# A change to a kernel

A Trainium2 kernel in Tile for eight cores. Each change is traced through the code before it is run; then its result is given, and at the end why.

## The inputs

From the reference program:

~~~python
kernel_name = 'mk_seq_postln_d1_jaxref_r8_e239b9'
~~~

The reference program's inputs, by name, type and shape, before any split over the cores:

~~~text
L0_attn_x: bfloat16 [4, 1024, 128]
L0_attn_W_attn: bfloat16 [384, 128]
L0_attn_b_attn: bfloat16 [384]
L0_attn_W_proj: bfloat16 [128, 128]
L0_attn_b_proj: bfloat16 [128]
L0_ffn_Wr: bfloat16 [128, 8]
L0_ffn_br: bfloat16 [8]
L0_ffn_W1: bfloat16 [8, 128, 512]
L0_ffn_b1: bfloat16 [8, 512]
L0_ffn_W2: bfloat16 [8, 512, 128]
L0_ffn_b2: bfloat16 [8, 128]
~~~

## The kernel

This version passes the check below. Lines that stand in the diff are not repeated here, as marked.

~~~python
import math
from contextlib import ExitStack
import ml_dtypes
import numpy as np
import concourse.bass as bass
import concourse.tile as tile
from concourse import mybir
from concourse.kernels.custom_comms.operand import get_peer_info
from concourse.libnrt import ArmIdentity
F32 = mybir.dt.float32
BF16 = mybir.dt.bfloat16
ALU = mybir.AluOpType
ACTF = mybir.ActivationFunctionType
ENG = mybir.EngineType
PSUM = bass.MemoryType.PSUM
T, C, NH, HD, E, H = 1024, 128, 16, 8, 8, 512
NM = 4
NKB = 8
def input_shard_spec():
    return {"L0_attn_x": (("core_a", "core_b"), None, None)}
def _tables():
    theta = 1.0 / 10000.0 ** (2.0 * np.arange(HD // 2, dtype=np.float32) / HD)
    seq = np.arange(1, T + 1, dtype=np.float32)
    ang = np.einsum("n,d->nd", seq, theta).astype(np.float32)
    ang = np.concatenate([ang, ang], axis=-1)
    f = (np.cos(ang) + np.sin(ang)).astype(np.float32)
    fk = np.tile(f.T, (NH, 1))
    fq = np.stack([fk[:, j::2] for j in range(2)])
    k = np.arange(128)[:, None]
    i = np.arange(64)[None, :]
    tri = np.stack([(2 * i + j >= k) for j in range(2)]).astype(np.float32)
    rmask = np.zeros((128, 4), np.float32)
    for p in range(128):
        rmask[p, (p // HD) % 4] = 1.0
    return (np.ascontiguousarray(fk), np.ascontiguousarray(fq), tri, rmask,
            np.eye(128, dtype=np.float32))
def phys_of_rank(arm, r):
    base = arm.logical - arm.logical % 8
    for k in range(128):
        a = ArmIdentity(k, n=128)
        if a.logical == base + r:
            return a.pa
# ... lines 43 to 48 stand in the diff
    out = outs[0]
    fk_np, fq_np, tri_np, rmask_np, id_np = _tables()
    fk_d = nc.inline_tensor(fk_np, name="fk_tab")
    tri_d = nc.inline_tensor(tri_np.astype(ml_dtypes.bfloat16), name="tri_tab")
    rmask_d = nc.inline_tensor(rmask_np, name="rmask_tab")
    id_d = nc.inline_tensor(id_np, name="id_tab")
    jv = nc.sync.snap(nc.sync.partition_id() & 1)
    with ExitStack() as ctx:
        P = lambda name, bufs=1, **kw: ctx.enter_context(tc.tile_pool(name=name, bufs=bufs, **kw))
        cst = P("cst")
# ... lines 59 to 67 stand in the diff
        wa = C1([128, 3, C], BF16, "wa")
        xq = C1([128, NM, C], BF16, "xq")
        idf = C1([128, 128], F32, "idf")
        fk = C1([128, T], F32, "fk")
        tri = C1([128, 64], BF16, "tri")
        ba = C1([128, 3], BF16, "ba")
        rmask = C1([128, 4], F32, "rmask")
        bv = C1([128, C], BF16, "bv")
        bp = C1([128, C], BF16, "bp")
        wp = C1([128, C], BF16, "wp")
        wr = C1([128, E], BF16, "wr")
        wr0 = C1([128, E], BF16, "wr0")
        w1 = C1([128, E, H], BF16, "w1")
        w1r = C1([128, E, H], BF16, "w1r")
        w2 = C1([128, E, 4, C], BF16, "w2")
        b2p = C1([128, C], BF16, "b2p")
        xv = x_in.rearrange("(m p two) c -> two p m c", two=2, p=128)
        nc.sync.dma_start(out=xk[:, 0:2, :], in_=x_in[0:256, :].rearrange("(k p) c -> p k c", p=128))
        nc.scalar.dma_start(out=wa[:], in_=ins["L0_attn_W_attn"].rearrange("(s o) c -> o s c", s=3))
        nc.sync.dma_start(out=fk[:, 0:256], in_=fk_d[:, 0:256])
        nc.sync.dma_start(out=tri[:], in_=tri_d[bass.ds(jv, 1)].squeeze(0))
        nc.sync.dma_start(out=xk[:, 2:8, :], in_=x_in[256:1024, :].rearrange("(k p) c -> p k c", p=128))
# ... lines 90 to 99 stand in the diff
        kTg = C1([128, 4, T], BF16, "kTg")
        vx = C1([128, NKB, NH, HD + 1], BF16, "vx")
        pd = [C1([128, NH, 128], BF16, f"pd{i}") for i in range(2)]
        x1b = [C1([128, C], BF16, f"x1b{m}") for m in range(NM)]
        x1T = [C1([128, C], F32, f"x1T{m}") for m in range(NM)]
        gT = [C1([128, 128], BF16, f"gT{m}") for m in range(NM)]
        mhalf = C1([128, 1], F32, "mhalf")
        eps = C1([128, 1], F32, "eps")
        land = C1([128, NM, 8, C], BF16, "land")
        nc.vector.memset(zz[:], 0.0)
        for g in range(4):
            nc.vector.memset(kTg[:, g, 0:256], 0.0)
        nc.vector.memset(pd[0][:], 0.0)
        nc.vector.memset(vx[:, 0:2], 1.0)
        nc.gpsimd.memset(idb[:], 1.0)
        nc.gpsimd.affine_select(idb[:], idb[:], [[-1, 128]], ALU.is_equal, 0.0, base=0, channel_multiplier=1)
        with nc.allow_non_contiguous_dma("small bias columns"):
            nc.gpsimd.dma_start(out=ba[:], in_=ins["L0_attn_b_attn"].rearrange("(s o) -> o s", s=3))
        nc.gpsimd.dma_start(out=rmask[:], in_=rmask_d[:, :])
        nc.gpsimd.dma_start(out=bv[:], in_=ins["L0_attn_b_attn"][256:384].partition_broadcast(128))
        for g in range(4):
            nc.gpsimd.memset(kTg[:, g, 256:512], 0.0)
        nc.gpsimd.memset(vx[:, 2:4], 1.0)
        nc.gpsimd.dma_start(out=bp[:], in_=ins["L0_attn_b_proj"][:].partition_broadcast(128))
        nc.gpsimd.dma_start(out=wr[0:127], in_=ins["L0_ffn_Wr"][0:127, :])
        nc.gpsimd.dma_start(out=wr0[:], in_=ins["L0_ffn_Wr"][127, :].partition_broadcast(128))
        nc.gpsimd.dma_start(out=wr[127:128], in_=ins["L0_ffn_br"][:].rearrange("(o e) -> o e", o=1))
        for g in range(4):
            nc.gpsimd.memset(kTg[:, g, 512:1024], 0.0)
        nc.gpsimd.memset(vx[:, 4:8], 1.0)
        nc.gpsimd.memset(b2p[:], 0.0)
        nc.gpsimd.dma_start(out=b2p[0:8, :], in_=ins["L0_ffn_b2"][:, :])
        for t in x1b + x1T:
            nc.gpsimd.memset(t[:], 1.0)
        for t in gT:
            nc.gpsimd.memset(t[:], 0.0)
        nc.gpsimd.memset(mhalf[:], -0.5)
        nc.gpsimd.memset(eps[:], 1e-5)
        nc.gpsimd.memset(pd[1][:], 0.0)
        nc.gpsimd.memset(land[:], 0.0)
        baf = C1([128, 3], F32, "baf")
        wrf = C1([128, E], F32, "wrf")
        wT = C1([128, 3, C], BF16, "wT")
        wpT = C1([128, C], BF16, "wpT")
        xkT = C1([128, T], BF16, "xkT")
        kT = C1([128, T], BF16, "kT")
        qT = C1([128, 512], BF16, "qT")
# ... lines 147 to 432 stand in the diff
                if not r:
                    cc.wait_entry_barrier(synchronizes=[land[:]])
                    tot = sum(bin(get_peer_info(phys_of_rank(arm, s), arm.pa).peer_dma_mask).count("1") for s in range(1, 8))
                for recv, ms in zip(cc.sems, SENDS):
                    if r:
                        info = get_peer_info(arm.pa, tgt)
                        for m in ms:
                            cc.remote_dma(land[:, m, r, :], land[:, m, 0, :], remote_sem=recv,
                                          pid=info.peer_pid, routing_id=info.peer_routing_id,
                                          dma_engine_mask=info.peer_dma_mask)
                    else:
                        cc.wait_inc(recv, tot * len(ms), acquire=[land[:, m, 1:8, :] for m in ms])
        ov = out.rearrange("b (m p j) c -> m p b (j c)", m=NM, j=2)
        for ms in SENDS:
            for k, m in enumerate(ms):
                [nc.sync, nc.scalar][k % 2].dma_start(
                    out=ov[m], in_=land[:, m, :, :].rearrange("p (b j) c -> p b (j c)", j=2))
~~~

## The check

Each version is built for the chip and then run in the instruction-level simulator with its race detector on. The run must end, and the outputs must be finite and agree with the reference within bounds. A version can fail by a data race, a semaphore race, a deadlock, NaN or inf, wrong values, a read of memory that it has not written, or a refusal by the build. The simulator fills memory that was never written with NaN and refuses most reads of bytes that still belong to an earlier tile. Tile gives a tile its slot at its first write; tiles of one tag take their slots in the order in which the code first writes them, while other ready work may be reordered; a deadlock over slots is found when the kernel is built.

## Change 1, to the kernel above

~~~diff
--- before.py
+++ after.py
@@ -43,6 +43,72 @@
     raise AssertionError
 ORDER = (0, 3, 2, 1)
 SENDS = ((0, 3), (2,), (1,))
+class Task:
+    def __init__(self, eng, dur, fn, deps, prio, acq, rel, ready):
+        self.eng, self.dur, self.fn, self.prio, self.acq, self.rel, self.ready = eng, dur, fn, prio, acq, rel, ready
+        self.deps = [d for d in deps if d is not None]
+        self.start = self.end = self.tok = None
+class Sched:
+    WIN = 0.12
+    def __init__(self, tokens, free):
+        self.tokens = {k: [0.0] * n for k, n in tokens.items()}
+        self.free = dict(free)
+        self.tasks = []
+        self.last = None
+    def add(self, eng, dur, fn, deps=(), prio=50.0, acq=(), rel=None, ready=0.0):
+        t = Task(eng, dur, fn, deps, prio, acq, rel, ready)
+        self.tasks.append(t)
+        return t
+    def slot(self, t, at=0.0):
+        c = []
+        for i, k in enumerate(t.acq):
+            if k[0] == "x":
+                if self.last.start is None:
+                    continue
+                k = "s" + k[1:]
+            if self.tokens[k]:
+                c.append((max(min(self.tokens[k]), at), i, k))
+        return min(c) if c else None
+    def est(self, t):
+        e = max(self.free[t.eng], t.ready)
+        for d in t.deps:
+            if d.start is None:
+                return None
+            e = max(e, d.end + (0.13 if d.eng == t.eng == "DVE" else 0.0 if d.eng == t.eng else 0.3 if d.eng == "Pool" else 0.22))
+        if t.acq:
+            best = self.slot(t)
+            if best is None:
+                return None
+            e = max(e, best[0])
+        return e
+    def run(self):
+        left = list(self.tasks)
+        self.tasks = []
+        while left:
+            by = {}
+            for t in left:
+                e = self.est(t)
+                if e is not None:
+                    by.setdefault(t.eng, []).append((e, t))
+            assert by, "no task can run"
+            pick = None
+            for c in by.values():
+                lo = min(e for e, _ in c)
+                e, t = min(((e, t) for e, t in c if e <= lo + self.WIN), key=lambda x: (x[1].prio, x[0]))
+                if pick is None or e < pick[0]:
+                    pick = (e, t)
+            e, t = pick
+            left.remove(t)
+            t.start = e
+            if t.acq:
+                k = self.slot(t, e)[2]
+                self.tokens[k].remove(min(self.tokens[k]))
+                t.tok = k
+            r = t.fn(t)
+            t.end = e + (r if isinstance(r, float) else t.dur)
+            self.free[t.eng] = t.end
+            if t.rel is not None:
+                self.tokens[t.rel.tok].append(t.end + 0.22)
 def kernel(tc, ins, outs):
     nc = tc.nc
     x_in = ins["L0_attn_x"][0]
@@ -59,9 +125,9 @@
         wk = P("wk", 4)
         pp = P("pp", 8)
         hbp = P("hbp", 2)
-        ps_s = P("ps_s", 2, space=PSUM)
+        ps_3 = P("ps_3", 1, space=PSUM)
+        ps_2 = P("ps_2", 1, space=PSUM)
         ps_a = P("ps_a", 1, space=PSUM)
-        ps_m = P("ps_m", 1, space=PSUM)
         ps_h = P("ps_h", 2, space=PSUM)
         C1 = lambda shape, dt, name: cst.tile(shape, dt, name=name)
         xk = C1([128, NKB, C], BF16, "xk")
@@ -90,10 +156,10 @@
         nc.sync.dma_start(out=fk[:, 256:1024], in_=fk_d[:, 256:1024])
         nc.sync.dma_start(out=xq[:], in_=xv[bass.ds(jv, 1)].squeeze(0))
         nc.sync.dma_start(out=wp[:], in_=ins["L0_attn_W_proj"][:, :])
+        nc.sync.dma_start(out=idf[:], in_=id_d[:, :])
         nc.sync.dma_start(out=w1[0:127], in_=ins["L0_ffn_W1"][:, 0:127, :].rearrange("e d h -> d e h"))
         nc.sync.dma_start(out=w1r[:], in_=ins["L0_ffn_W1"][:, 127, :].partition_broadcast(128))
         nc.sync.dma_start(out=w1[127:128, :, :], in_=ins["L0_ffn_b1"].rearrange("e (o h) -> o e h", o=1))
-        nc.sync.dma_start(out=idf[:], in_=id_d[:, :])
         nc.sync.dma_start(out=w2[:], in_=ins["L0_ffn_W2"].rearrange("e (p c) d -> p e c d", c=4))
         idb = C1([128, 128], BF16, "idb")
         zz = C1([128, 512], BF16, "zz")
@@ -147,286 +213,362 @@
         qm = C1([128, NM, 4, 128], BF16, "qm")
         xr = C1([128, NM, C], F32, "xr")
         scale = 1.0 / math.sqrt(HD)
-        def fill(warm, n):
+        def warm_up(n):
+            warm = ps_3.tile([128, 512], F32, name="warm", tag="s")
             for _ in range(n):
                 nc.tensor.matmul(warm[:], zz[:, 0:128], zz[:], start=True, stop=True)
-        def keys_T(k0, n, eng):
-            px = ps_h.tile([128, 512], BF16, name="px", tag="h")
+        sc = Sched({"h": 2, "s3": 1, "s2": 1, "acc": 1, "p": 8, "hb": 2},
+                   {"PE": 3.3, "ACT": 2.5, "DVE": 3.0, "Pool": 16.5, "none": 0.0})
+        psum = {"h": ps_h, "s3": ps_3, "s2": ps_2, "acc": ps_a}
+        add = sc.add
+        XA, XB = 3.3, 6.0
+        def ptile(t, shape, dt, name):
+            tag = {"h": "h", "acc": "acc"}.get(t.tok, "s")
+            t.tile = psum[t.tok].tile(shape, dt, name=name, tag=tag)
+            return t.tile
+        def wt_fn(t):
+            pt = ptile(t, [128, 3, C], BF16, "pt")
+            for k in range(3):
+                nc.tensor.transpose(pt[:, k, :], wa[:, k, :], idb[:])
+        t_baf = add("DVE", 0.1, lambda t: nc.vector.tensor_copy(baf[:], ba[:]) and None, prio=0, ready=4.0)
+        t_wt = add("PE", 0.3, wt_fn, prio=0, acq=("h",), ready=3.4)
+        t_w = add("ACT", 0.37, lambda t: nc.scalar.copy(wT[:], t_wt.tile[:]) and None, [t_wt], 0, rel=t_wt)
+        t_x, t_k, t_g, t_v, t_q = {}, {}, {}, {}, {}
+        def keys_T(k0, n, ready, prio):
+            def fn(t):
+                px = ptile(t, [128, 512], BF16, "px")
+                for q in range(n):
+                    nc.tensor.transpose(px[:, q * 128:(q + 1) * 128], xk[:, k0 + q, :], idb[:])
+            a = add("PE", 0.07 * n, fn, prio=prio, acq=("h",), ready=ready)
+            b = add("DVE", 0.07 * n + 0.07, lambda t: nc.vector.tensor_copy(
+                xkT[:, k0 * 128:(k0 + n) * 128], a.tile[:, 0:n * 128]) and None, [a], prio, rel=a)
             for q in range(n):
-                nc.tensor.transpose(px[:, q * 128:(q + 1) * 128], xk[:, k0 + q, :], idb[:])
-            eng(xkT[:, k0 * 128:(k0 + n) * 128], px[:, 0:n * 128])
-        def keys_K(lo, n):
-            pk = ps_h.tile([128, 512], F32, name="pk", tag="h")
-            sl = slice(lo, lo + n)
-            nc.tensor.matmul(pk[:, 0:n], wT[:, 1, :], xkT[:, sl], start=True, stop=True)
-            nc.vector.scalar_tensor_tensor(kT[:, sl], pk[:, 0:n], baf[:, 1:2], fk[:, sl], op0=ALU.add, op1=ALU.mult)
-        def keys_G(lo, n, engs):
-            for g in range(4):
-                r, sl = slice(32 * g, 32 * g + 32), slice(lo, lo + n)
-                engs[g % len(engs)](kTg[r, g, sl], kT[r, sl])
-        def queries(m):
-            pq = ps_h.tile([128, 128], F32, name="pq", tag="h")
-            nc.tensor.matmul(pq[:], wT[:, 0, :], xkT[:, bass.ds(jpe + 256 * m, 128, 2)], start=True, stop=True)
-            nc.vector.scalar_tensor_tensor(qT[:, 128 * m:128 * m + 128], pq[:], baf[:, 0:1],
-                                           fk[:, bass.ds(jdv + 256 * m, 128, 2)], op0=ALU.add, op1=ALU.mult)
-        def q_mask(m, r, eng):
-            o, i = qm[:, m, r, :], qT[:, 128 * m:128 * m + 128]
-            if eng is nc.scalar:
-                nc.scalar.activation(o, i, ACTF.Copy, scale=rmask[:, r:r + 1])
-            else:
-                eng.tensor_scalar(o, i, rmask[:, r:r + 1], None, op0=ALU.mult)
-        def keys_V(k0, n):
-            pv = ps_h.tile([128, 4, C], F32, name="pv", tag="h")
+                t_x[k0 + q] = b
+        def keys_K(k0, n, prio, ready=0.0):
+            w, sl = n * 128, slice(k0 * 128, (k0 + n) * 128)
+            def fn(t):
+                pk = ptile(t, [128, 512], F32, "pk")
+                nc.tensor.matmul(pk[:, 0:w], wT[:, 1, :], xkT[:, sl], start=True, stop=True)
+            a = add("PE", 0.066 * n, fn, [t_w] + [t_x[k0 + q] for q in range(n)], prio, acq=("h",))
+            b = add("DVE", 0.13 * n + 0.13, lambda t: nc.vector.scalar_tensor_tensor(
+                kT[:, sl], a.tile[:, 0:w], baf[:, 1:2], fk[:, sl], op0=ALU.add, op1=ALU.mult) and None,
+                [a, t_baf], prio, rel=a, ready=ready)
+            def gfn(t):
+                for g in range(4):
+                    r = slice(32 * g, 32 * g + 32)
+                    nc.vector.tensor_copy(kTg[r, g, sl], kT[r, sl])
+            c = add("DVE", 0.13 * n + 0.28, gfn, [b], prio)
             for q in range(n):
-                nc.tensor.matmul(pv[:, q, :], xkT[:, (k0 + q) * 128:(k0 + q + 1) * 128], wT[:, 2, :], start=True, stop=True)
-            nc.vector.tensor_tensor(
+                t_k[k0 + q], t_g[k0 + q] = b, c
+        def keys_V(k0, n, prio):
+            def fn(t):
+                pv = ptile(t, [128, 4, C], F32, "pv")
+                for q in range(n):
+                    nc.tensor.matmul(pv[:, q, :], xkT[:, (k0 + q) * 128:(k0 + q + 1) * 128], wT[:, 2, :], start=True, stop=True)
+            a = add("PE", 0.068 * n, fn, [t_w] + [t_x[k0 + q] for q in range(n)], prio, acq=("h",))
+            b = add("DVE", 0.14 * n + 0.07, lambda t: nc.vector.tensor_tensor(
                 vx[:, k0:k0 + n, :, 0:HD],
-                pv[:, 0:n].rearrange("p k (h d) -> p k h d", h=NH),
+                a.tile[:, 0:n].rearrange("p k (h d) -> p k h d", h=NH),
                 bv[:].rearrange("p (h d) -> p h d", h=NH).unsqueeze(1).to_broadcast([128, n, NH, HD]),
-                op=ALU.add)
-        def q_all(m, eng=None):
-            queries(m)
-            for r in range(4):
-                q_mask(m, r, eng or nc.vector)
-        def rest():
-            cp = nc.vector.tensor_copy
-            keys_V(0, 2)
-            yield
-            keys_T(4, 4, cp)
-            yield
-            q_all(3)
-            yield
-            keys_T(2, 2, cp)
-            yield
-            keys_K(256, 256)
-            keys_G(256, 256, [cp, nc.gpsimd.tensor_copy])
-            yield
-            keys_V(2, 2)
-            pt = ps_h.tile([128, C], BF16, name="ptp", tag="h")
-            nc.tensor.transpose(pt[:], wp[:], idb[:])
-            cp(wpT[:], pt[:])
-            nc.gpsimd.tensor_tensor(xr[:], xq[:], bp[:].unsqueeze(1).to_broadcast([128, NM, C]), op=ALU.add)
+                op=ALU.add) and None, [a], prio, rel=a, ready=5.0)
+            for q in range(n):
+                t_v[k0 + q] = b
+        def queries(m, prio, act=False):
+            def fn(t):
+                pq = ptile(t, [128, 128], F32, "pq")
+                nc.tensor.matmul(pq[:], wT[:, 0, :], xkT[:, bass.ds(jpe + 256 * m, 128, 2)], start=True, stop=True)
+            sl = slice(128 * m, 128 * m + 128)
+            a = add("PE", 0.07, fn, [t_w, t_x[2 * m], t_x[2 * m + 1]], prio, acq=("h",))
+            b = add("DVE", 0.26, lambda t: nc.vector.scalar_tensor_tensor(
+                qT[:, sl], a.tile[:], baf[:, 0:1], fk[:, bass.ds(jdv + 256 * m, 128, 2)],
+                op0=ALU.add, op1=ALU.mult) and None, [a, t_baf], prio, rel=a)
+            def mfn(t):
+                for r in range(4):
+                    if act:
+                        nc.scalar.activation(qm[:, m, r, :], qT[:, sl], ACTF.Copy, scale=rmask[:, r:r + 1])
+                    else:
+                        nc.vector.tensor_scalar(qm[:, m, r, :], qT[:, sl], rmask[:, r:r + 1], None, op0=ALU.mult)
+            t_q[m] = add("ACT" if act else "DVE", 1.1 if act else 0.65, mfn, [b], prio)
+        keys_T(0, 2, XA, 0)
+        queries(0, 0, act=True)
+        keys_K(0, 2, 1)
+        keys_V(0, 2, 6)
+        keys_T(4, 4, XB, 2)
+        queries(3, 3)
+        keys_T(2, 2, XB, 4)
+        keys_K(2, 2, 5, ready=7.5)
+        keys_V(2, 2, 6.5)
+        keys_K(4, 4, 7, ready=7.5)
+        keys_V(4, 4, 8)
+        queries(2, 12)
+        queries(1, 13)
+        def wp_fn(t):
+            nc.tensor.transpose(ptile(t, [128, C], BF16, "ptp")[:], wp[:], idb[:])
+        a = add("PE", 0.07, wp_fn, prio=9, acq=("h",), ready=9.0)
+        t_wp = add("DVE", 0.13, lambda t, a=a: nc.vector.tensor_copy(wpT[:], a.tile[:]) and None, [a], 9, rel=a)
+        t_xr = add("Pool", 1.1, lambda t: nc.gpsimd.tensor_tensor(
+            xr[:], xq[:], bp[:].unsqueeze(1).to_broadcast([128, NM, C]), op=ALU.add) and None, prio=1, ready=9.0)
+        def wr_fn(t):
             nc.gpsimd.tensor_copy(wrf[:], wr[:])
             nc.gpsimd.tensor_tensor(wrf[0:127], wr[0:127], wr0[0:127], op=ALU.subtract)
-            yield
-            keys_K(512, 512)
-            yield
-            keys_G(512, 512, [cp, nc.gpsimd.tensor_copy])
-            yield
-            keys_V(4, 4)
-            yield
-            q_all(2)
-            yield
-            q_all(1)
-            yield
+        t_wr = add("Pool", 0.4, wr_fn, prio=2, ready=15.0)
+        t_w1 = [add("DVE", 0.34, lambda t, e=e: nc.vector.tensor_tensor(
+            w1[0:127, e, :], w1[0:127, e, :], w1r[0:127, e, :], op=ALU.subtract) and None, prio=34, ready=17.0)
+            for e in range(E)]
+        items = []
+        for n, m in enumerate(ORDER):
+            kbs = [0, 1, 2, 3, 6, 7, 4, 5] if n == 1 else [2 * m, 2 * m + 1] + list(range(2 * m))
+            for kb in kbs:
+                items += [(n, m, kb, g) for g in ((0, 2) if kb == 2 * m + 1 else range(4))]
+        bursts, i = [], 0
+        while i < len(items):
+            k = 2 if len(bursts) % 2 else 3
+            bursts.append(items[i:i + k])
+            i += k
+        is_half = lambda it: it[2] == 2 * it[1] + 1
+        def runs(burst):
+            r, k = [], 0
+            key = lambda it: (it[0], is_half(it))
+            while k < len(burst):
+                l = k
+                while l < len(burst) and key(burst[l]) == key(burst[k]):
+                    l += 1
+                r.append((k, l))
+                k = l
+            return r
+        accs, nleft, t_av = {}, {m: 0 for m in ORDER}, {m: [] for m in ORDER}
+        prev_s, prev_e, half_av = None, None, {}
+        for i, burst in enumerate(bursts):
+            rows32 = len(burst) == 3 and not any(map(is_half, burst))
+            def s_fn(t, burst=burst, rows32=rows32):
+                s = ptile(t, [128, 3 if t.tok == "s3" else 2, 512], F32, "s")
+                for k, (n, m, kb, g) in enumerate(burst):
+                    ks = slice(kb * 128, (kb + 1) * 128)
+                    if is_half(burst[k]):
+                        for gi in range(2):
+                            nc.tensor.matmul(s[:, k, 256 * gi:256 * gi + 256].rearrange("p (r q) -> p r q", r=4),
+                                             kTg[:, g + gi, ks], qm[:, m, :, 64:128], start=True, stop=True)
+                    elif rows32:
+                        rows = slice(32 * g, 32 * g + 32)
+                        nc.tensor.matmul(s[:, k, :].rearrange("p (r q) -> p r q", r=4), kT[rows, ks], qm[rows, m, :, :],
+                                         start=True, stop=True, tile_position=(32 * g, 0))
+                    else:
+                        nc.tensor.matmul(s[:, k, :].rearrange("p (r q) -> p r q", r=4), kTg[:, g, ks], qm[:, m, :, :],
+                                         start=True, stop=True)
+            deps = [prev_s] + [(t_k if rows32 else t_g)[it[2]] for it in burst] + [t_q[it[1]] for it in burst]
+            ts = prev_s = add("PE", 0.48 if rows32 else 0.265 * len(burst), s_fn, deps, 20 + i * 0.01, acq=("s2" if i % 2 else "s3",))
+            rr = runs(burst)
+            ph = {}
+            for ri, (k0, k1) in enumerate(rr):
+                n, m, kb, g0 = burst[k0]
+                half, nk = is_half(burst[k0]), k1 - k0
+                lastrun = ri == len(rr) - 1
+                if half:
+                    o = pd[n % 2][:, 4 * g0:4 * g0 + 8 * nk, 64:128]
+                    def e_fn(t, o=o, ts=ts, k0=k0, k1=k1):
+                        nc.scalar.activation(o, ts.tile[:, k0:k1, :].rearrange("p k (h q) -> p (k h) q", q=64), ACTF.Exp, scale=scale)
+                    te = add("ACT", 0.427 * nk + 0.05, e_fn, [ts, prev_e] + half_av.get((n - 2), []), 20 + i * 0.01, rel=ts if lastrun else None)
+                    prev_e = te
+                    tm = add("DVE", 0.27 * nk + 0.07, lambda t, o=o, nk=nk: nc.vector.tensor_tensor(
+                        o, o, tri[:].unsqueeze(1).to_broadcast([128, 8 * nk, 64]), op=ALU.mult) and None, [te], 18)
+                    tms = [tm]
+                else:
+                    def e_fn(t, ts=ts, k0=k0, k1=k1, ph=ph):
+                        if "p" not in ph:
+                            ph["p"] = pp.tile([128, 12, 128], BF16, name="p")
+                        nc.scalar.activation(ph["p"][:, 4 * k0:4 * k1, :], ts.tile[:, k0:k1, :].rearrange("p k (r q) -> p (k r) q", r=4),
+                                             ACTF.Exp, scale=scale)
+                    te = add("ACT", 0.427 * nk + 0.05, e_fn, [ts, prev_e], 20 + i * 0.01, rel=ts if lastrun else None)
+                    prev_e = te
+                    dk = [k for k in range(k0, k1) if burst[k][2] == 2 * m]
+                    tms = [te]
+                    if dk:
+                        dve = n in (0, NM - 1)
+                        def m_fn(t, ph=ph, dk=dk, dve=dve):
+                            o = ph["p"][:, 4 * dk[0]:4 * dk[-1] + 4, 0:64]
+                            (nc.vector if dve else nc.gpsimd).tensor_tensor(
+                                o, o, tri[:].unsqueeze(1).to_broadcast([128, 4 * len(dk), 64]), op=ALU.mult)
+                        tms = [add("DVE" if dve else "Pool", (0.135 if dve else 0.51) * len(dk) + 0.09, m_fn, [te], 18)]
+                nleft[m] += 1
+                def av_fn(t, burst=burst, k0=k0, k1=k1, ph=ph, n=n, m=m, half=half):
+                    first = m not in accs
+                    if first:
+                        accs[m] = ps_a.tile([128, NH, HD + 1], F32, name="acc", tag="acc")
+                    nleft[m] -= 1
+                    for k in range(k0, k1):
+                        kb, g = burst[k][2], burst[k][3]
+                        for hh in range(8 if half else 4):
+                            h = 4 * g + hh
+                            nc.tensor.matmul(accs[m][:, h, :], pd[n % 2][:, h, :] if half else ph["p"][:, 4 * k + hh, :], vx[:, kb, h, :],
+                                             start=(first and k == k0 and hh == 0), stop=nleft[m] == 0, skip_group_check=True)
+                ta = add("PE", 0.025 * nk * (8 if half else 4), av_fn,
+                         tms + [t_v[burst[k][2]] for k in range(k0, k1)] + t_av[m][:1], 25 + i * 0.01,
+                         acq=() if t_av[m] else ("acc",))
+                t_av[m].append(ta)
+                if half:
+                    half_av.setdefault(n, []).append(ta)
+        W = lambda shape, dt, name: wk.tile(shape, dt, name=name)
+        s_last = prev_s
+        t_fin, mo_tiles, n_out = {}, {}, {m: 0 for m in ORDER}
+        def post(n, m):
+            d = {}
+            cp = 10 + n * 0.1 if n < NM - 1 else 9.0
+            final = n == NM - 1
+            def y_fn(t):
+                rec = W([128, NH, 1], F32, "rec")
+                nc.vector.reciprocal(rec[:], accs[m][:, :, HD:HD + 1])
+                d["y"] = W([128, NH, HD], BF16, "y")
+                nc.vector.tensor_tensor(d["y"][:], accs[m][:, :, 0:HD], rec[:].to_broadcast([128, NH, HD]), op=ALU.mult)
+            ty = add("DVE", 0.5, y_fn, t_av[m], cp, rel=t_av[m][0])
+            def yp_fn(t):
+                nc.tensor.transpose(ptile(t, [128, 128], BF16, "yp")[:], d["y"][:].rearrange("p h d -> p (h d)"), idb[:])
+            a = add("PE", 0.07, yp_fn, [ty], cp, acq=("h",))
+            def yT_fn(t, a=a):
+                d["yT"] = W([128, 128], BF16, "yT")
+                nc.vector.tensor_copy(d["yT"][:], a.tile[:])
+            b = add("DVE", 0.13, yT_fn, [a], cp, rel=a)
+            def zp_fn(t):
+                nc.tensor.matmul(ptile(t, [128, C], F32, "zp")[:], d["yT"][:], wpT[:], start=True, stop=True)
+            a = add("PE", 0.07, zp_fn, [b, t_wp], cp, acq=("h",))
+            def z_fn(t, a=a):
+                d["z"] = W([128, C], F32, "z")
+                nc.vector.tensor_tensor(d["z"][:], a.tile[:], xr[:, m, :], op=ALU.add)
+            b = add("DVE", 0.2, z_fn, [a, t_xr], cp, rel=a)
+            def st_fn(key, zk):
+                def fn(t):
+                    st = W([128, 6], F32, "st")
+                    nc.vector.bn_stats(st[:], d[zk][:])
+                    d["mv" + key] = W([128, 2], F32, "mv")
+                    nc.vector.bn_aggr(d["mv" + key][:], st[:])
+                    if key == "1" or not final:
+                        d["ve"] = W([128, 1], F32, "ve")
+                        nc.vector.tensor_scalar(d["ve"][:], d["mv" + key][:, 1:2], 1e-5, None, op0=ALU.add)
+                return fn
+            def pow_fn(t):
+                d["rs"] = W([128, 1], F32, "rs")
+                nc.gpsimd.tensor_tensor(d["rs"][:], d["ve"][:], mhalf[:], op=ALU.pow)
+            b = add("DVE", 0.6, st_fn("1", "z"), [b], cp)
+            b = add("Pool", 0.51, pow_fn, [b], cp)
+            def x1_fn(t):
+                d["x1"] = W([128, C], F32, "x1")
+                nc.vector.tensor_scalar(d["x1"][:], d["z"][:], d["mv1"][:, 0:1], d["rs"][:], op0=ALU.subtract, op1=ALU.mult)
+            tx1 = add("DVE", 0.26, x1_fn, [b], cp)
+            tx1b = add("Pool", 0.23, lambda t: nc.gpsimd.tensor_copy(x1b[m][:, 0:127], d["x1"][:, 0:127]) and None, [tx1], cp + 0.05)
+            def xp_fn(t):
+                nc.tensor.transpose(ptile(t, [128, C], F32, "xp")[:], d["x1"][:], idf[:])
+            a = add("PE", 0.14, xp_fn, [tx1], cp, acq=("h",))
+            b = add("DVE", 0.2, lambda t, a=a: nc.vector.tensor_copy(x1T[m][0:127], a.tile[0:127]) and None, [a], cp, rel=a)
+            def lp_fn(t):
+                nc.tensor.matmul(ptile(t, [128, E], F32, "lp")[:], x1T[m][:], wrf[:], start=True, stop=True)
+            a = add("PE", 0.15, lp_fn, [b, t_wr], cp, acq=("h",))
+            def mx_fn(t, a=a):
+                d["top"] = W([128, 8], F32, "top")
+                nc.vector.max(d["top"][:], a.tile[:])
+                d["nm"] = W([128, 1], F32, "nm")
+                nc.vector.tensor_scalar(d["nm"][:], d["top"][:, 0:1], -1.0, None, op0=ALU.mult)
+            b = add("DVE", 0.28, mx_fn, [a], cp)
+            def ex_fn(t, a=a):
+                d["ex"] = W([128, E], F32, "ex")
+                nc.scalar.activation(d["ex"][:], a.tile[:], ACTF.Exp, bias=d["nm"][:])
+                if final:
+                    sd0 = W([128, 1], F32, "sd0")
+                    nc.scalar.activation(sd0[:], eps[:], ACTF.Sqrt)
+            b = add("ACT", 1.5 if final else 0.15, ex_fn, [b], cp)
+            def em_fn(t, a=a):
+                d["em"] = W([128, E, 1], BF16, "em")
+                d["sm"] = W([128, 1], F32, "sm")
+                nc.vector.scalar_tensor_tensor(d["em"][:, :, 0], a.tile[:], d["top"][:, 1:2], d["ex"][:], op0=ALU.is_ge, op1=ALU.mult, accum_out=d["sm"][:])
+            tem = add("DVE", 0.14, em_fn, [b], cp, rel=a)
+            def rsm_fn(t):
+                d["rsm"] = W([128, 1], F32, "rsm")
+                nc.vector.reciprocal(d["rsm"][:], d["sm"][:])
+            trs = add("DVE", 0.07, rsm_fn, [tem], 30)
+            def gt_fn(t):
+                nc.tensor.matmul(ptile(t, [8, 128], F32, "gtp")[:], d["em"][:, :, 0], idb[:], start=True, stop=True)
+            ag = add("PE", 0.07, gt_fn, [tem], 30, acq=("h",))
+            tgt = add("DVE", 0.2, lambda t: nc.vector.tensor_copy(gT[m][0:8, :], ag.tile[:]) and None, [ag], 30, rel=ag)
+            txg = []
+            for hf in range(2):
+                def D_fn(t, hf=hf):
+                    if hf == 0:
+                        d["D"] = W([128, E, 128], BF16, "D")
+                        d["xg"] = W([128, E, 128], BF16, "xg")
+                    es = slice(4 * hf, 4 * hf + 4)
+                    nc.gpsimd.affine_select(d["D"][:, es], d["em"][:, es].to_broadcast([128, 4, 128]), [[0, 4], [-1, 128]],
+                                            ALU.is_equal, 0.0, base=0, channel_multiplier=1)
+                tD = add("Pool", 0.58, D_fn, [tem], cp + 0.01 * hf)
+                def gp_fn(t, hf=hf):
+                    nc.tensor.matmul(ptile(t, [128, 4, 128], F32, "gp")[:], x1b[m][:], d["D"][:, 4 * hf:4 * hf + 4, :], start=True, stop=True)
+                a = add("PE", 0.27, gp_fn, [tD, tx1b], cp, acq=("h",))
+                useact = final and hf == 1
+                def xg_fn(t, a=a, hf=hf, useact=useact):
+                    (nc.scalar.copy if useact else nc.vector.tensor_copy)(d["xg"][:, 4 * hf:4 * hf + 4, :], a.tile[:])
+                txg.append(add("ACT" if useact else "DVE", 0.48 if useact else 0.6, xg_fn, [a], cp, rel=a))
+            touts, trel = [], []
+            tmo = None
             for e in range(E):
-                nc.vector.tensor_tensor(w1[0:127, e, :], w1[0:127, e, :], w1r[0:127, e, :], op=ALU.subtract)
-                yield
-        def rstd(mv):
-            ve = wk.tile([128, 1], F32, name="ve")
-            nc.vector.tensor_scalar(ve[:], mv[:, 1:2], 1e-5, None, op0=ALU.add)
-            rs = wk.tile([128, 1], F32, name="rs")
-            nc.gpsimd.tensor_tensor(rs[:], ve[:], mhalf[:], op=ALU.pow)
-            return rs
-        def stats(z):
-            st = wk.tile([128, 6], F32, name="st")
-            nc.vector.bn_stats(st[:], z[:])
-            mv = wk.tile([128, 2], F32, name="mv")
-            nc.vector.bn_aggr(mv[:], st[:])
-            return mv
-        tail = [False]
-        busy_mo = [None]
-        moe_active = [False]
-        flip = [0]
-        def post(m, acc):
-            rec = wk.tile([128, NH, 1], F32, name="rec")
-            nc.vector.reciprocal(rec[:], acc[:, :, HD:HD + 1])
-            y = wk.tile([128, NH, HD], BF16, name="y")
-            nc.vector.tensor_tensor(y[:], acc[:, :, 0:HD], rec[:].to_broadcast([128, NH, HD]), op=ALU.mult)
-            yield
-            yp = ps_h.tile([128, 128], BF16, name="yp", tag="h")
-            nc.tensor.transpose(yp[:], y[:].rearrange("p h d -> p (h d)"), idb[:])
-            yT = wk.tile([128, 128], BF16, name="yT")
-            nc.vector.tensor_copy(yT[:], yp[:])
-            yield
-            zp = ps_h.tile([128, C], F32, name="zp", tag="h")
-            nc.tensor.matmul(zp[:], yT[:], wpT[:], start=True, stop=True)
-            z = wk.tile([128, C], F32, name="z")
-            nc.vector.tensor_tensor(z[:], zp[:], xr[:, m, :], op=ALU.add)
-            mv = stats(z)
-            rs = rstd(mv)
-            yield
-            yield
-            x1 = wk.tile([128, C], F32, name="x1")
-            nc.vector.tensor_scalar(x1[:], z[:], mv[:, 0:1], rs[:], op0=ALU.subtract, op1=ALU.mult)
-            nc.gpsimd.tensor_copy(x1b[m][:, 0:127], x1[:, 0:127])
-            yield
-            xp = ps_h.tile([128, C], F32, name="xp", tag="h")
-            nc.tensor.transpose(xp[:], x1[:], idf[:])
-            nc.vector.tensor_copy(x1T[m][0:127], xp[0:127])
-            yield
-            lp = ps_h.tile([128, E], F32, name="lp", tag="h")
-            nc.tensor.matmul(lp[:], x1T[m][:], wrf[:], start=True, stop=True)
-            lg = lp
-            top = wk.tile([128, 8], F32, name="top")
-            nc.vector.max(top[:], lg[:])
-            nm = wk.tile([128, 1], F32, name="nm")
-            nc.vector.tensor_scalar(nm[:], top[:, 0:1], -1.0, None, op0=ALU.mult)
-            yield
-            ex = wk.tile([128, E], F32, name="ex")
-            nc.scalar.activation(ex[:], lg[:], ACTF.Exp, bias=nm[:])
-            if m == ORDER[-1]:
-                sd0 = wk.tile([128, 1], F32, name="sd0")
-                nc.scalar.activation(sd0[:], eps[:], ACTF.Sqrt)
-            yield
-            em = wk.tile([128, E, 1], BF16, name="em")
-            sm = wk.tile([128, 1], F32, name="sm")
-            nc.vector.scalar_tensor_tensor(em[:, :, 0], lg[:], top[:, 1:2], ex[:], op0=ALU.is_ge, op1=ALU.mult, accum_out=sm[:])
-            D = wk.tile([128, E, 128], BF16, name="D")
-            for a in range(2):
-                nc.gpsimd.affine_select(D[:, 4 * a:4 * a + 4], em[:, 4 * a:4 * a + 4].to_broadcast([128, 4, 128]), [[0, 4], [-1, 128]],
-                                        ALU.is_equal, 0.0, base=0, channel_multiplier=1)
-            rsm = wk.tile([128, 1], F32, name="rsm")
-            nc.vector.reciprocal(rsm[:], sm[:])
-            yield
-            yield
-            xg = wk.tile([128, E, 128], BF16, name="xg")
-            for a in range(2):
-                gp_ = ps_h.tile([128, 4, 128], F32, name="gp_", tag="h")
-                nc.tensor.matmul(gp_[:], x1b[m][:], D[:, a * 4:(a + 1) * 4, :], start=True, stop=True)
-                (nc.scalar.copy if tail[0] and a else nc.vector.tensor_copy)(xg[:, a * 4:(a + 1) * 4, :], gp_[:])
-                yield
-            gp_ = ps_h.tile([8, 128], F32, name="gtp", tag="h")
-            nc.tensor.matmul(gp_[:], em[:, :, 0], idb[:], start=True, stop=True)
-            nc.vector.tensor_copy(gT[m][0:8, :], gp_[:])
-            yield
-            while busy_mo[0] is not None:
-                yield
-            busy_mo[0] = m
-            moe_active[0] = True
-            hbs = hbp.tile([128, E, 4, 128], BF16, name="hbs")
-            mo, pend, e = None, [], 0
-            def hidden(hp, e):
-                for c in range(4):
-                    nc.tensor.matmul(hp[:, c, :], w1[:, e, :].rearrange("p (q c) -> p c q", c=4)[:, c, :], xg[:, e, :], start=True, stop=True)
-            def outs_mm(es):
-                for e in es:
+                def hid_fn(t, e=e):
+                    if "hbs" not in d:
+                        d["hbs"] = hbp.tile([128, E, 4, 128], BF16, name="hbs")
+                    hp = ptile(t, [128, 4, 128], F32, "hp")
                     for c in range(4):
-                        nc.tensor.matmul(mo[:], hbs[:, e, c, :], w2[:, e, c, :], start=(e == 0 and c == 0), stop=(e == E - 1 and c == 3))
+                        nc.tensor.matmul(hp[:, c, :], w1[:, e, :].rearrange("p (q c) -> p c q", c=4)[:, c, :], d["xg"][:, e, :], start=True, stop=True)
+                intail = n >= NM - 2
+                a = add("PE", 0.27, hid_fn, [txg[e // 4], t_w1[e]], 40 + n, acq=("h", "x3", "x2") if intail else ("h",))
+                def relu_fn(t, a=a, e=e):
+                    if t.eng == "ACT":
+                        nc.scalar.activation(d["hbs"][:, e], a.tile[:], ACTF.Relu)
+                    else:
+                        nc.vector.tensor_scalar(d["hbs"][:, e], a.tile[:], 0.0, None, op0=ALU.max)
+                act = (final and e % 2) or (n == NM - 2 and e % 2 and e > 3)
+                b = add("ACT" if act else "DVE", 0.48 if act else 0.6, relu_fn, [a], 35 + n, rel=a)
+                trel.append(b)
+            gate = trel[3]
+            for e in range(E):
+                def out_fn(t, e=e):
+                    if m not in mo_tiles:
+                        mo_tiles[m] = ptile(t, [128, C], F32, "mo")
+                    mo = mo_tiles[m]
+                    for c in range(4):
+                        first = n_out[m] == 0
+                        n_out[m] += 1
+                        nc.tensor.matmul(mo[:], d["hbs"][:, e, c, :], w2[:, e, c, :], start=first, stop=n_out[m] == 33)
                     if e == 0:
-                        nc.tensor.matmul(mo[:], gT[m][:], b2p[:], start=False, stop=False)
-            while e < E:
-                n = 2 if tail[0] and e < E - 1 else 1
-                if n == 2:
-                    hp = ps_s.tile([128, 2, 4, 128], F32, name="hp", tag="s")
-                    for k in range(2):
-                        hidden(hp[:, k], e + k)
-                    nc.vector.tensor_scalar(hbs[:, e], hp[:, 0], 0.0, None, op0=ALU.max)
-                    nc.scalar.activation(hbs[:, e + 1], hp[:, 1], ACTF.Relu)
+                        n_out[m] += 1
+                        nc.tensor.matmul(mo[:], gT[m][:], b2p[:], start=False, stop=n_out[m] == 33)
+                if tmo is None:
+                    tmo = add("PE", 0.34, out_fn, [trel[0], tgt, gate], 38 + n, acq=("h",), ready=19.5)
+                    touts.append(tmo)
                 else:
-                    hp = ps_h.tile([128, 4, 128], F32, name="hp", tag="h")
-                    hidden(hp, e)
-                    nc.vector.tensor_scalar(hbs[:, e], hp[:], 0.0, None, op0=ALU.max)
-                if mo is None:
-                    mo = ps_m.tile([128, C], F32, name="mo", tag="mo")
-                outs_mm(pend)
-                pend = list(range(e, e + n))
-                e += n
-                yield
-            outs_mm(pend)
-            moe_active[0] = False
-            z2 = wk.tile([128, C], F32, name="z2")
-            nc.vector.scalar_tensor_tensor(z2[:], mo[:], rsm[:], x1[:], op0=ALU.mult, op1=ALU.add)
-            busy_mo[0] = None
-            mv2 = stats(z2)
-            if m != ORDER[-1]:
-                rs2 = rstd(mv2)
+                    touts.append(add("PE", 0.27, out_fn, [trel[e], tmo], 38 + n))
+            def z2_fn(t):
+                d["z2"] = W([128, C], F32, "z2")
+                nc.vector.scalar_tensor_tensor(d["z2"][:], mo_tiles[m][:], d["rsm"][:], d["x1"][:], op0=ALU.mult, op1=ALU.add)
+            b = add("DVE", 0.26, z2_fn, touts + [trs], 9, rel=tmo)
+            b = add("DVE", 0.6 if not final else 0.5, st_fn("2", "z2"), [b], 9)
+            if not final:
+                b = add("Pool", 0.51, pow_fn, [b], 9.5)
             else:
-                sd = wk.tile([128, 1], F32, name="sd")
-                nc.scalar.activation(sd[:], mv2[:, 1:2], ACTF.Sqrt, bias=eps[:])
-                rs2 = wk.tile([128, 1], F32, name="rs2")
-                nc.vector.reciprocal(rs2[:], sd[:])
-            yield
-            yield
-            nc.vector.tensor_scalar(land[:, m, 0, :], z2[:], mv2[:, 0:1], rs2[:], op0=ALU.subtract, op1=ALU.mult)
+                def sd_fn(t):
+                    d["sd"] = W([128, 1], F32, "sd")
+                    nc.scalar.activation(d["sd"][:], d["mv2"][:, 1:2], ACTF.Sqrt, bias=eps[:])
+                b = add("ACT", 0.2, sd_fn, [b], 9)
+                def rc_fn(t):
+                    d["rs"] = W([128, 1], F32, "rs")
+                    nc.vector.reciprocal(d["rs"][:], d["sd"][:])
+                b = add("DVE", 0.07, rc_fn, [b], 9)
+            t_fin[m] = add("DVE", 0.26, lambda t: nc.vector.tensor_scalar(
+                land[:, m, 0, :], d["z2"][:], d["mv2"][:, 0:1], d["rs"][:], op0=ALU.subtract, op1=ALU.mult) and None, [b], 9)
+        for n, m in enumerate(ORDER):
+            post(n, m)
+        sc.last = s_last
         coll = tc.collective(replica_groups=[list(range(8))], shared_outs=[land[:, :, 1:8, :]], sems=len(SENDS))
         with coll as cc:
             with tc.manual_schedule(engines={ENG.PE, ENG.Activation, ENG.DVE, ENG.Pool}):
                 jpe = nc.tensor.snap(nc.tensor.partition_id() & 1)
                 jdv = nc.vector.snap(nc.vector.partition_id() & 1)
-                warm = ps_s.tile([128, 512], F32, name="warm", tag="s")
-                fill(warm, 4)
-                nc.vector.tensor_copy(baf[:], ba[:])
-                pt = ps_h.tile([128, 3, C], BF16, name="pt", tag="h")
-                for s in range(3):
-                    nc.tensor.transpose(pt[:, s, :], wa[:, s, :], idb[:])
-                nc.scalar.copy(wT[:], pt[:])
-                keys_T(0, 2, nc.vector.tensor_copy)
-                queries(0)
-                keys_K(0, 256)
-                fill(warm, 3)
-                for r in range(4):
-                    q_mask(0, r, nc.scalar)
-                keys_G(0, 256, [nc.vector.tensor_copy])
-                halves = []
-                for n, m in enumerate(ORDER):
-                    kbs = [0, 1, 2, 3, 6, 7, 4, 5] if n == 1 else [2 * m, 2 * m + 1] + list(range(2 * m))
-                    for i, kb in enumerate(kbs):
-                        for gp in range(2):
-                            halves.append((n, m, kb, gp, i == 0 and gp == 0, i == len(kbs) - 1 and gp == 1))
-                accs = {}
-                gens = [rest()]
-                avq = []
-                def av(item):
-                    (n, m, kb, gp, first, last), p = item
-                    if first:
-                        accs[m] = ps_a.tile([128, NH, HD + 1], F32, name="acc", tag="acc")
-                    acc = accs[m]
-                    for hh in range(8):
-                        h = gp * 8 + hh
-                        nc.tensor.matmul(acc[:, h, :], p[:, hh, :], vx[:, kb, h, :],
-                                         start=(first and hh == 0), stop=last, skip_group_check=True)
-                    if last:
-                        gens.append(post(m, acc))
-                        next(gens[-1])
-                def step():
-                    for g in list(gens):
-                        try:
-                            next(g)
-                        except StopIteration:
-                            gens.remove(g)
-                for i, hs in enumerate(halves):
-                    n, m, kb, gp, first, last = hs
-                    half = kb == 2 * m + 1
-                    nq = 64 if half else 128
-                    q0 = 128 - nq
-                    s = ps_s.tile([128, 2, 512], F32, name="s", tag="s")
-                    again = 2 if n >= 1 and not moe_active[0] and not half else 1
-                    for gi in [0] * again + [1]:
-                        nc.tensor.matmul(
-                            s[:, gi, 0:4 * nq].rearrange("p (r q) -> p r q", r=4),
-                            kTg[:, gp * 2 + gi, kb * 128:(kb + 1) * 128], qm[:, m, :, q0:128],
-                            start=True, stop=True)
-                    p = pd[n % 2][:, 8 * gp:8 * gp + 8, :] if half else pp.tile([128, 8, 128], BF16, name="p")
-                    nc.scalar.activation(
-                        p[:, :, q0:128].rearrange("p (g r) q -> p g r q", g=2),
-                        s[:, :, 0:4 * nq].rearrange("p g (r q) -> p g r q", r=4), ACTF.Exp, scale=scale)
-                    lag = 2
-                    if kb >= 2 * m:
-                        dve = half or n in (0, NM - 1)
-                        sl = p[:, :, q0:q0 + 64]
-                        (nc.vector if dve else nc.gpsimd).tensor_tensor(
-                            sl, sl, tri[:].unsqueeze(1).to_broadcast([128, 8, 64]), op=ALU.mult)
-                        lag = 2 if dve else 4
-                    avq.append((i + lag, (hs, p)))
-                    while avq and avq[0][0] <= i:
-                        av(avq.pop(0)[1])
-                    step()
-                while avq:
-                    av(avq.pop(0)[1])
-                tail[0] = True
-                while gens:
-                    step()
+                warm_up(4)
+                sc.run()
             for arm in tc.SwitchCoreId([ENG.Pool], n=128):
                 r = arm.logical % 8
                 tgt = phys_of_rank(arm, 0)
~~~

### Trace

1. Hunks in order.
   - A `Task`/`Sched` pair is added. It is Python only and decides the order in which instructions are emitted.
   - Pools: `ps_s` (2) and `ps_m` go; `ps_3` (1) and `ps_2` (1) come.
   - The DMA of `idf` moves before the `w1` loads.
   - Generators become tasks. `p` grows from `[128, 8, 128]` to `[128, 12, 128]`. Scores go in bursts of 3 and 2 items. Some use `kT[rows]` with `tile_position=(32 * g, 0)`. `mo` moves into tag "h".
   - The driver becomes `warm_up(4)` and `sc.run()`.

2. PSUM space. `ps_3` holds `[128, 3, 512]` F32, 3 banks. `ps_2` holds 2, `ps_a` 1 (16·9·4 = 576 bytes), `ps_h` 2. The sum is 8 of the 8 banks the Trainium skill's PSUM page gives. `warm` and the tail `hp` fit inside tag "s"; `mo` and `gp` fit one bank. In SBUF `pp` grows from 16 to 24 KiB per partition; constants are near 80 KiB, `wk` near 26, `hbp` 16, so the total is around 150 KiB. It fits.

3. Burst construction. Items: m=0 gives 4+2 = 6, m=3 gives 7·4+2 = 30, m=2 gives 22, m=1 gives 14; 72 in all. Pairs 3+2 give 70 after 28 bursts; burst 28 takes the last 2 and acquires "s3". Burst 0 is (kb 0, g 0..2), burst 1 is (kb 0, g 3) and (kb 1, g 0), a half. Exp reads only `ts.tile[:, k0:k1, :]`, so the unwritten third bank of burst 28 is not read.

4. Are the row-tiled scores the same values? `rows32` needs three non-half items. `kT[rows, ks]` times `qm[rows, m]` contracts 32 partitions; in `kTg[:, g]` all other rows are zero, so the product is equal. `kT` is written by task `b` of `keys_K`, which is `t_k`, and that is in the deps. Three successive items have distinct g, for example 3, 0, 1.
   The Trainium skill's PSUM page warns that different row tiles must not write one bank together. Each item owns `s[:, k, :]`, 512 F32, a whole bank, and reuse of the bank comes after the Exp that releases it. Start partitions 0/32/64/96 match the tile position. Closed.

5. Half items. Two matmuls write columns 0..255 and 256..511 of a bank, both with `start=True`. The second clears bits, not data, and neither accumulates further. Column `256*gi + 64*r + q` read as `(h q)` gives h = 4·gi + r. The output is `pd[n % 2][:, 4*g0:4*g0+8*nk, 64:128]`: g0=0, nk=2 gives 16 heads; g0=2, nk=1 gives heads 8..15. Columns 0..63 stay zero from the memset. Could n=2 overwrite `pd[0]` before the AV of n=0 is emitted? The deps include `half_av.get((n - 2), [])`, already complete when n=2 is added.

6. AV accumulation. The first run in `t_av[m]` acquires "acc"; all others depend on it through `t_av[m][:1]`. Its first matmul has `start=True` and clears the bank's bits; each other head then overwrites at its first write and adds later. Order among later runs does not matter. `ty` depends on every AV task and returns the token of `t_av[m][0]`, so the next `acc` is emitted after its reader. `stop` on only the last run leaves some heads without it; the skill says `last_mm` has no effect, and `skip_group_check=True` is set.

7. Diagonal mask. `dk` selects kb == 2m inside a run; these are contiguous because g runs 0..3 consecutively. The mask covers `4*dk[0]:4*dk[-1]+4`, queries 0..63, in `p`, an SBUF tile, so Pool may do it. AV depends on `tms`; for a run with both masked and unmasked items, the mask task itself depends on `te`. Closed.

8. `mo`. Task `tmo` is e=0: four matmuls, then `gT`, count 5. Seven others add 28, total 33. `first` is true only at count 0, and every other out depends on `tmo`. `stop` falls on the last issued. `z2` depends on all `touts` and `trs`.

9. Can slots lock? Tag "h" has two tokens. All uses except `mo` are released by a task that needs no further "h": `px` by a copy, `zp` by `z`, `lp` by `em` after its three readers, `gp` by `xg`.
   Two `mo` tiles held together would starve the hidden tasks of n=0 or n=1, which may use only "h". `assert by` would then stop the build. `mo` of n needs `trel[3]` of that n. Exp work is about 0.45 per item: n=0 ends near 9, n=1 near 22, n=2 near 32, n=3 near 38. The `post` chain takes about 9 before hidden work. n=0 starts hidden work after `w1` is ready at 17, with about 8·0.6 of relu plus 8·0.34 of subtraction; n=1 reaches it near 31, n=2 beyond 40. The earlier hiddens also have lower numbers in `40 + n` and `35 + n`. For n=2 and 3 the alternatives `x3`, `x2` open once `s_last` has started, so two held `mo` tiles do not stop them. By estimate no lock, though the exact greedy schedule is not computed here.

10. Tokens "p" and "hb" are declared but never acquired. Is `pp` (8 slots) at risk? A slot is taken at the Exp of burst i and, if the AV tasks run in burst order, freed by AV of burst i−8. If that AV sat on PE behind a score waiting for this Exp, a cycle would form. The worst delay is Pool, busy until 16.5 and then running `xr` for 1.1, while kb 6 of n=1 is masked on Pool. Its Exp is around 15, its mask near 18 to 20: about 4 bursts. At the start of n=2 the first AV also waits on a Pool mask, around 3 bursts. Both stay under 8. `hbs` (2 slots): n=2 writes it near 40, when the outs of n=0 are long emitted; n=3 follows n=1 by over 10. Closed by margin.

11. `wk` tags, four slots. `rec`, `y`, `D`, `xg`, `x1`, `rsm` and `ex` occur once per n, four in all. `st`, `mv` and `rs` occur eight times, `ve` seven; their readers (`x1_fn`, `pow_fn`, the final land write) follow soon. `d["rs"]` is rebound only after `x1_fn` ran, since `z2` depends on that chain. `D_fn` for hf=1 needs `d["D"]` from hf=0: same dep and engine, lower prio first. Closed.

12. Emission order against data. A task becomes eligible only when all its deps have `start` set, so every producer is emitted before its reader, and Tile adds the waits. `baf` precedes `keys_K` and `queries` through `t_baf`; `wpT`, `xr`, `wrf` and `w1` have `t_wp`, `t_xr`, `t_wr` and `t_w1[e]`. `x1b[m]` is covered by `tx1b`; row constants 1.0 remain from the memsets. `gT` is covered by `tgt`. `jpe` and `jdv` are bound before `sc.run()`. Loop variables in deferred functions are default arguments or locals of `post` and the `keys_*` helpers; `a` and `e` are pinned where rebound.

13. Engine legality. Pool touches `wr`, `xr`, `D`, `x1b`, `p` and `rs`, all SBUF. DVE ops take one PSUM tensor each: `em` uses `a.tile` with `ex` in SBUF. The Exp over three banks is one read by one engine, and the skill's errata page allows a multi-bank read. The removed second `fill` had no reader. The `idf` DMA keeps its destination and source.

14. Weighing. No certain fault was found. The riskiest new access is the row-tiled score into three banks, closed by `s[:, k, :]` being one bank each and by the release after Exp. The remaining risk is a lock over the unguarded `pp` slots or over two `mo` in tag "h", which the estimated times keep apart. The forecast is a pass.

Verdict before the run: it passes the check (chance of passing: 82 in 100).

### Result

The version deadlocked.

~~~text
concourse.bass_interp.DeadlockException: Deadlock detected!
Tile hbs_1119 (needed by I-1129, InstTensorScalarPtr from kernel.py::522) is waiting for a slot of tag 'hbs' (without tag= or offset=, a tile's tag is its name) of pool 'hbp' (bufs=2); all of that tag's slots are held by hbs_1088, hbs_865.
Tile hp_1139 (needed by I-1140, InstMatmult from kernel.py::515) is waiting for a slot of tag 's' of pool 'ps_3' (bufs=1); all of that tag's slots are held by hp_1120.
If the tiles on a line above must be live at the same time, raise bufs= for their tag or give some of them another tag.
Core 0, ins I-1137, InstTensorCopy from kernel.py::489 deadlocked waiting for instruction I-1129, InstTensorScalarPtr from kernel.py::522 to start in instruction I-1137
Core 0, ins I-1138, InstTensorScalarPtr from kernel.py::522 deadlocked waiting for instruction I-1137, InstTensorCopy from kernel.py::489 to start in instruction I-1138
Core 0, ins I-1141, InstMatmult from kernel.py::515 deadlocked waiting for instruction I-1140, InstMatmult from kernel.py::515 to start in instruction I-1141
Core 0, ins I-1142, InstMatmult from kernel.py::515 deadlocked waiting for instruction I-1141, InstMatmult from kernel.py::515 to start in instruction I-1142
Core 0, ins I-1146, InstMatmult from kernel.py::515 deadlocked waiting for instruction I-1145, InstMatmult
~~~

## Trying a fix

hbs_1119 gets its slot at its first write, relu I-1129, but hbs_1088 and hbs_865 hold both slots of `hbp`. hp_1139 waits for hp_1120, likely the tile that I-1129 reads, in `ps_3`. So PE stops at I-1140, in front of the `out_fn` matmuls that would free an older hbs: a cycle. The change declares `"hb": 2` but no task acquires it; step 10 dismissed this by time. Hidden tasks of n must follow every out of n-2. Gating them before they take PSUM keeps a waiting relu from holding a token. `busy_mo`, which the change dropped, kept one `mo` at a time; without it two can take both "h" tokens, so `tmo` gets that order back. Token `"p": 8` has the same slip: the patch makes exps follow the AV tasks eight bursts back.

~~~diff
--- before.py
+++ after.py
@@ -338,5 +338,5 @@
             return r
         accs, nleft, t_av = {}, {m: 0 for m in ORDER}, {m: [] for m in ORDER}
-        prev_s, prev_e, half_av = None, None, {}
+        prev_s, prev_e, half_av, p_av = None, None, {}, {}
         for i, burst in enumerate(bursts):
             rows32 = len(burst) == 3 and not any(map(is_half, burst))
@@ -379,5 +379,5 @@
                         nc.scalar.activation(ph["p"][:, 4 * k0:4 * k1, :], ts.tile[:, k0:k1, :].rearrange("p k (r q) -> p (k r) q", r=4),
                                              ACTF.Exp, scale=scale)
-                    te = add("ACT", 0.427 * nk + 0.05, e_fn, [ts, prev_e], 20 + i * 0.01, rel=ts if lastrun else None)
+                    te = add("ACT", 0.427 * nk + 0.05, e_fn, [ts, prev_e] + p_av.get(i - 8, []), 20 + i * 0.01, rel=ts if lastrun else None)
                     prev_e = te
                     dk = [k for k in range(k0, k1) if burst[k][2] == 2 * m]
@@ -406,4 +406,5 @@
                          acq=() if t_av[m] else ("acc",))
                 t_av[m].append(ta)
+                p_av.setdefault(i, []).append(ta)
                 if half:
                     half_av.setdefault(n, []).append(ta)
@@ -411,4 +412,5 @@
         s_last = prev_s
         t_fin, mo_tiles, n_out = {}, {}, {m: 0 for m in ORDER}
+        t_outs = {}
         def post(n, m):
             d = {}
@@ -505,5 +507,5 @@
                     (nc.scalar.copy if useact else nc.vector.tensor_copy)(d["xg"][:, 4 * hf:4 * hf + 4, :], a.tile[:])
                 txg.append(add("ACT" if useact else "DVE", 0.48 if useact else 0.6, xg_fn, [a], cp, rel=a))
-            touts, trel = [], []
+            touts, trel = t_outs.setdefault(n, []), []
             tmo = None
             for e in range(E):
@@ -515,5 +517,5 @@
                         nc.tensor.matmul(hp[:, c, :], w1[:, e, :].rearrange("p (q c) -> p c q", c=4)[:, c, :], d["xg"][:, e, :], start=True, stop=True)
                 intail = n >= NM - 2
-                a = add("PE", 0.27, hid_fn, [txg[e // 4], t_w1[e]], 40 + n, acq=("h", "x3", "x2") if intail else ("h",))
+                a = add("PE", 0.27, hid_fn, [txg[e // 4], t_w1[e]] + t_outs.get(n - 2, []), 40 + n, acq=("h", "x3", "x2") if intail else ("h",))
                 def relu_fn(t, a=a, e=e):
                     if t.eng == "ACT":
@@ -538,5 +540,5 @@
                         nc.tensor.matmul(mo[:], gT[m][:], b2p[:], start=False, stop=n_out[m] == 33)
                 if tmo is None:
-                    tmo = add("PE", 0.34, out_fn, [trel[0], tgt, gate], 38 + n, acq=("h",), ready=19.5)
+                    tmo = add("PE", 0.34, out_fn, [trel[0], tgt, gate] + t_outs.get(n - 1, []), 38 + n, acq=("h",), ready=19.5)
                     touts.append(tmo)
                 else:
~~~

Every reader of an old `hbs` is emitted before the third one's first matmul, so no queue can block it. At most one `mo` stays in tag "h", and the other token always circulates, so `assert by` should hold. All new edges point to earlier bursts or earlier n, and no space is added. The order of emission moves, which could expose a `wk` slot shortage or a fault that the deadlock hid; both look less likely than a pass. Chance of passing: 85 in 100.

The patched version was refused by the build.

~~~text
AssertionError: no task can run
~~~

### A second try, on top of the first

The first patch fell short. The run ends in `run()`, before any slot is tried, so it does not test the hbs cause. Its edges alone form no loop; a loop needs a token. `"acc"` goes to whichever first AV task is emitted first. For n=0 that AV waits for a DVE mask of priority 18, behind keys and queries of 0 to 13. Burst 2 already holds n=1 items of kb 0, which need no mask, so n=1 likely takes `"acc"` first and keeps it until `ty`, after all its AV tasks. The AV of burst 0 then cannot run, and the `p_av` edge makes the exp of burst 8 wait for it: no task can run. The change lost the emission order that `avq` gave. The first AV of n must follow all AV tasks of n-1.

~~~diff
--- before.py
+++ after.py
@@ -403,5 +403,5 @@
                                              start=(first and k == k0 and hh == 0), stop=nleft[m] == 0, skip_group_check=True)
                 ta = add("PE", 0.025 * nk * (8 if half else 4), av_fn,
-                         tms + [t_v[burst[k][2]] for k in range(k0, k1)] + t_av[m][:1], 25 + i * 0.01,
+                         tms + [t_v[burst[k][2]] for k in range(k0, k1)] + (t_av[m][:1] or (t_av[ORDER[n - 1]] if n else [])), 25 + i * 0.01,
                          acq=() if t_av[m] else ("acc",))
                 t_av[m].append(ta)
~~~

Runs are added in order of n, so the list of n-1 is complete at the first AV of n. `"acc"` then passes in that order, each `ty` gives it back, and exps wait only for earlier bursts. Tokens "h" and the score tokens go back through tasks that need no token, and `mo` keeps its order, so no loop is left. The inversion is inferred, not seen; `wk` slots or a hidden fault remain the risk. Chance of passing: 82 in 100.

The patched version passed the check.

The pass bears out the `hbs` cause and the `"acc"` cause together. The second try's edge is all that separates the refused build from the pass, but no output prints the order in which `"acc"` was taken. The first try's edges were not tested apart, so the pass does not show which of them the `hbs` deadlock needed. The patched version was not run on a chip. The patch cures the deadlock but may over-order: the `p_av` and `tmo` edges guard slots that no message named. "At most one `mo`" is false: `rel=tmo` sits on `z2`, so two can be held briefly. Tags of `wk` such as `mv` also have no token.

## Why change 1 failed

A tile that no acquired token counts is bounded only by the emitted order. `est` looks at the engine's free time, `ready`, dependencies and tokens; `prio` decides only within `WIN = 0.12`. Before the change, `while busy_mo[0] is not None` admitted one block at a time. The second fault has its own rule: a token held across a whole block must be handed on in block order, once an edge makes work that the holder must finish before it gives the token back wait for an earlier block.

On a chip. The build stops while the instructions are being ordered, so no program exists and nothing reaches a chip.

The trace in hindsight. Step 10 went wrong. It saw that "hb" was "declared but never acquired", then closed with "n=3 follows n=1 by over 10. Closed by margin". Any three of the four blocks include n=0 with n=2 or n=1 with n=3, so at least one of that step's two `hbs` estimates did not keep its pair apart. Step 14 then left `hbp` out of the risks it listed as remaining.

Step 9's "The earlier hiddens also have lower numbers in `40 + n`" is true, but it gives that margin no support, since an earlier start wins outside the window. `acq=("h", "x3", "x2") if intail else ("h",)` also gives the last two blocks more slots than their predecessors. The absence of any `acq` with "hb" already showed that no token enforced two. No step weighed the removal of the `busy_mo` wait.

Step 6 shows that one `acc` is read before the next is written, but it does not ask which n takes "acc" first. Without the `p_av` edge of the first try no run stopped there. If n=1 took "acc" first, as the second try infers, step 10's "The worst delay is Pool" was false as well: the AV of burst 0 then waited for every AV of n=1, which has 30 items, or about 12 bursts. Step 9's two `mo` tiles and step 10's `pp` worry are named by no message, and no run tested their edges alone.

To carry over. When a generated emission order replaces a wait that admitted one user at a time, check that every pool with fewer slots than tiles has a token some task acquires and releases, or dependencies that bound its live tiles as in the patch, or work out the emitted order and count the live tiles. A priority number or an estimated time does not bound how many tiles are live. Before adding an edge, check who may hold each token that the awaited task still needs.
